# A change to a kernel

A Trainium2 kernel in Tile. Each change is traced through the code before it is run; then its result is given, and at the end why.

## The inputs

From the reference program:

~~~python
kernel_name = 'mk_gnn_ffn_d1_gnn_r8_b6500b'
def setup_inputs(seed: int=0):
    np.random.seed(seed)
    _w = jnp.asarray
    def _rec_inputs():
        import jax
        import jax.numpy as jnp
        _gk = jax.random.key(seed)
        x = -0.0002928 + 1 * jax.random.normal(jax.random.fold_in(_gk, 1), (2048, 256), jnp.float32)
        _s = jax.random.randint(jax.random.fold_in(_gk, 2), (32768,), 0, 2048, jnp.int32)
        _d = jax.random.randint(jax.random.fold_in(_gk, 3), (32768,), 0, 2048, jnp.int32)
        _loop = jnp.arange(2048, dtype=jnp.int32)
        src = jnp.concatenate([_s, _d, _loop])
        dst = jnp.concatenate([_d, _s, _loop])
        _o = jnp.argsort(dst, stable=True)
        src = src[_o]
        dst = dst[_o]
        edge_weight = 0.000469736 + 0.999927 * jax.random.normal(jax.random.fold_in(_gk, 12), (67584,), jnp.float32)
        node_vec1 = jax.random.uniform(jax.random.fold_in(_gk, 13), (2048, 1), jnp.float32, 0.0, 1)
        return (x, src, dst, edge_weight, node_vec1)
    x, src, dst, edge_weight, node_vec1 = _rec_inputs()
    def _L0_gnn_setup():
        import jax, jax.numpy as jnp
        import numpy as np
        IN_FEATURES = 2048
        OUT_FEATURES = 2048
        NNZ = 125000
        BATCH = 256
        key = jax.random.key(seed)
        k1, k2, k3 = jax.random.split(key, 3)
        x = jax.random.normal(k1, (IN_FEATURES, BATCH), dtype=jnp.float32)
        values = jax.random.normal(k2, (NNZ,), dtype=jnp.float32)
        indices = jax.random.randint(k3, (2, NNZ), 0, OUT_FEATURES, dtype=jnp.int64)
        bias = jnp.zeros((OUT_FEATURES, 1), dtype=jnp.float32)
        return {'x': x, 'values': values, 'indices': indices, 'bias': bias}
    _L0_gnn_all = _L0_gnn_setup()
    _L0_gnn_in = {k: v for k, v in _L0_gnn_all.items() if k in ()}
    del _L0_gnn_all
    def _L0_ffn_setup():
        import jax, jax.numpy as jnp
        import numpy as np
        TOP_K = 2
        LN_EPS = 1e-05
        key = jax.random.key(seed)
        ks = jax.random.split(key, 8)
        B, S, D, E, H = (16, 1024, 256, 8, 1024)
        x = jax.random.normal(ks[0], (B, S, D), dtype=jnp.float32)
        Wr = jax.random.normal(ks[1], (D, E), dtype=jnp.float32) * 0.1
        br = jnp.zeros((E,), dtype=jnp.float32)
        ln_g = jnp.ones((E, D), dtype=jnp.float32)
        ln_b = jnp.zeros((E, D), dtype=jnp.float32)
        W1 = jax.random.normal(ks[2], (E, D, H), dtype=jnp.float32) * (1.0 / np.sqrt(D))
        b1 = jnp.zeros((E, H), dtype=jnp.float32)
        W2 = jax.random.normal(ks[3], (E, H, D), dtype=jnp.float32) * (1.0 / np.sqrt(H))
        b2 = jnp.zeros((E, D), dtype=jnp.float32)
        return {'x': x, 'Wr': Wr, 'br': br, 'ln_g': ln_g, 'ln_b': ln_b, 'W1': W1, 'b1': b1, 'W2': W2, 'b2': b2}
    _L0_ffn_all = _L0_ffn_setup()
    _L0_ffn_in = {k: v for k, v in _L0_ffn_all.items() if k in ('Wr', 'br', 'ln_g', 'ln_b', 'W1', 'b1', 'W2', 'b2')}
    del _L0_ffn_all
    return {'x': x, 'src': src, 'dst': dst, 'edge_weight': edge_weight, 'node_vec1': node_vec1, 'L0_ffn_Wr': _L0_ffn_in['Wr'], 'L0_ffn_br': _L0_ffn_in['br'], 'L0_ffn_ln_g': _L0_ffn_in['ln_g'], 'L0_ffn_ln_b': _L0_ffn_in['ln_b'], 'L0_ffn_W1': _L0_ffn_in['W1'], 'L0_ffn_b1': _L0_ffn_in['b1'], 'L0_ffn_W2': _L0_ffn_in['W2'], 'L0_ffn_b2': _L0_ffn_in['b2']}
~~~

## The kernel

This version passes the check below. Parts that the changes do not touch are left out, as marked.

~~~python
from contextlib import ExitStack
import concourse.bass as bass
import concourse.tile as tile
from concourse import mybir
from concourse._compat import with_exitstack
from concourse.bass import ds
from concourse.masks import make_identity
F32 = mybir.dt.float32
BF16 = mybir.dt.bfloat16
F16 = mybir.dt.float16
I32 = mybir.dt.int32
AF = mybir.ActivationFunctionType
OP = mybir.AluOpType
# ... lines 14 to 19 stand in the diff
def kernel_body(
    ctx: ExitStack,
    tc: tile.TileContext,
    x: bass.AP,
    src: bass.AP,
    dst: bass.AP,
    edge_weight: bass.AP,
    node_vec1: bass.AP,
    Wr: bass.AP,
    br: bass.AP,
    ln_g: bass.AP,
    ln_b: bass.AP,
    W1: bass.AP,
    b1: bass.AP,
    W2: bass.AP,
    b2: bass.AP,
    out: bass.AP,
):
    nc = tc.nc
    N, D = x.shape
    NE, _, H = W1.shape
    E = src.shape[0]
    NB = N // P
    EJ = E // P
    KD = D // P
    KH = H // P
    GC = 2
    NG = N // GC
    GQ = NG // P
    RK = NB * GC
# ... lines 50 to 56 stand in the diff
    NF = (2 * N // P + NE - 1) // TT
    NU = NF + NE
    DX = D + NE
    RW = D + 4
    AHEAD = 2
    EARLY = 3
    consts = ctx.enter_context(tc.tile_pool(name="consts", bufs=1))
    small = ctx.enter_context(tc.tile_pool(name="small", bufs=2))
    dram = ctx.enter_context(tc.tile_pool(name="dram", bufs=1, space=DRAM))
    gnn = ctx.enter_context(ExitStack())
    xpool = gnn.enter_context(tc.tile_pool(name="xpool", bufs=1))
    first_i = xpool.tile([P, 1], I32, name="first_i")
    nc.sync.dma_start(first_i, dst.rearrange("(p j) -> p j", p=P)[:, 0:1])
    acc = consts.tile([P, NB, DX], F32, name="acc")
    xv = x.rearrange("(b p) d -> p b d", p=P)
    xn_sb = xpool.tile([P, NB, DX], F32, name="xn_sb")
    for q in range(4):
        s = slice(q * NB // 4, (q + 1) * NB // 4)
        (nc.sync, nc.scalar)[q % 2].dma_start(acc[:, s, :D], xv[:, s, :])
    nv_rows = small.tile([NB, P], F32, name="nv_rows", bufs=1)
    nc.sync.dma_start(nv_rows, node_vec1.rearrange("(b p) o -> b (p o)", p=P))
    b1_rows = small.tile([NE * KH, P], F32, name="b1_rows", bufs=1)
    nc.sync.dma_start(b1_rows, b1.rearrange("e (c p) -> (e c) p", p=P))
    g_rows = small.tile([NE * KD, P], F32, name="g_rows", bufs=1)
    nc.sync.dma_start(g_rows, ln_g.rearrange("e (k p) -> (e k) p", p=P))
    be_rows = small.tile([NE * KD, P], F32, name="be_rows", bufs=1)
    nc.sync.dma_start(be_rows, ln_b.rearrange("e (k p) -> (e k) p", p=P))
    wr_sb = consts.tile([P, KD, NE], F32, name="wr_sb")
    nc.scalar.dma_start(wr_sb, Wr.rearrange("(k p) e -> p k e", p=P))
    br_sb = consts.tile([P, NE], F32, name="br_sb")
    nc.scalar.dma_start(br_sb, bass.AP(tensor=br.tensor, offset=br.offset, ap=[[0, P], [1, NE]]))
    ident = consts.tile([P, P], F32, name="ident")
    make_identity(nc, ident)
    jp = consts.tile([P, P], I32, name="jp")
    nc.gpsimd.iota(jp, pattern=[[1, P]], base=0, channel_multiplier=-1)
    before = consts.tile([P, P], BF16, name="before")
    nc.vector.tensor_scalar(before, jp, 0.0, None, op0=OP.is_gt)
# ... lines 94 to 104 left out
    tok1 = consts.tile([P, NB, 4], F16, name="tok1")
    nc.gpsimd.iota(tok1, pattern=[[P, NB], [0, 4]], base=1, channel_multiplier=1,
                   allow_small_or_imprecise_dtypes=True)
    spare_r = consts.tile([P, TT], F32, name="spare_r")
    nc.gpsimd.iota(spare_r, pattern=[[P, TT]], base=N, channel_multiplier=1,
                   allow_small_or_imprecise_dtypes=True)
    seen = consts.tile([P, NE], F32, name="seen")
    nc.gpsimd.iota(seen, pattern=[[NB, NE]], base=0, channel_multiplier=0,
                   allow_small_or_imprecise_dtypes=True)
    lists = consts.tile([P, P], F32, name="lists")
    slot_e = consts.tile([P, NU], F32, name="slot_e")
    tile_0 = consts.tile([P, TT, NU], F32, name="tile_0")
    slot_i = consts.tile([1, NU + 2], I32, name="slot_i")
    xr_d = dram.tile([N + TS, RW], F32, name="xr_d")
    y_d = dram.tile([N + TS, D], F32, name="y_d")
    cols_d = dram.tile([NE, P, KH + 2 * KD], F32, name="cols_d")
    none = consts.tile([P, RW], F32, name="none")
    nc.vector.memset(none, 0.0)
    nc.vector.memset(none[:, D:D + 2], -1.0)
    iota_b = consts.tile([P, P], BF16, name="iota_b")
    nc.vector.tensor_copy(iota_b, iota_p)
    iota_h = consts.tile([P, P], F16, name="iota_h")
    nc.vector.tensor_copy(iota_h, iota_p)
    col0 = consts.tile([P, GQ], F32, name="col0")
    nc.gpsimd.iota(col0, pattern=[[GC * P, GQ]], base=0, channel_multiplier=GC,
                   allow_small_or_imprecise_dtypes=True)
    col16 = consts.tile([P, GQ], F32, name="col16")
    nc.vector.tensor_scalar(col16, col0, -float(NB), None, op0=OP.mult)
    colm = consts.tile([P, GQ], F32, name="colm")
    nc.vector.tensor_scalar(colm, col0, -1.0, -0.5, op0=OP.mult, op1=OP.add)
    colp = consts.tile([P, GQ], F32, name="colp")
# ... lines 136 to 147 stand in the diff
    used_q = find.tile([P, GQ], F32, name="used_q")
    blk = find.tile([P, GQ], F32, name="blk")
    blk_i = find.tile([P, GQ], I32, name="blk_i")
    mid = find.tile([P, GQ], F32, name="mid")
    at = find.tile([P, GQ], F32, name="at")
    at_i = find.tile([P, GQ], I32, name="at_i")
    def find_blocks(pf, q0, q1):
        less = find.tile([P, GQ, P], F32, name="less")
        l = less[:, q0:q1, :]
        nc.vector.tensor_tensor(l, pf[:, None, :].to_broadcast([P, q1 - q0, P]),
                                col0[:, q0:q1, None].to_broadcast([P, q1 - q0, P]), OP.is_lt)
        nc.vector.tensor_reduce(blk[:, q0:q1], l, AX.X, OP.add)
        nc.vector.tensor_scalar(blk[:, q0:q1], blk[:, q0:q1], -1.0, 0.0, op0=OP.add, op1=OP.max)
        nc.vector.tensor_copy(blk_i[:, q0:q1], blk[:, q0:q1])
        nc.vector.tensor_scalar(mid[:, q0:q1], blk[:, q0:q1], float(EJ), EJ / 2, op0=OP.mult,
                                op1=OP.add)
    def get_run(q):
        runs[q] = find.tile([P, EJ], I32, name="run", bufs=3)
        nc.gpsimd.indirect_dma_start(
            out=runs[q],
            out_offset=None,
            in_=dst.rearrange("(p j) -> p j", p=P),
            in_offset=bass.IndirectOffsetOnAxis(ap=blk_i[:, q:q + 1], axis=0),
        )
    nc.scalar.activation(find.tile([P, 1], F32, name="sign_0"), eps_sb, AF.Sign)
    def count_before(q):
# ... lines 174 to 207 stand in the diff
        cl = prep.tile([P, P], F32, name="cl")
        nc.scalar.activation(cl, d_i, AF.Identity, bias=col16[:, q:q + 1], scale=float(NB))
        b_i = prep.tile([P, P], I32, name="b_i")
        nc.vector.tensor_scalar(b_i, s_i, 7, None, op0=OP.arith_shift_right)
        f = prep.tile([P, 2, P], F32, name="f")
        nc.vector.scalar_tensor_tensor(f[:, 0, :], b_i, -float(P), s_i, op0=OP.mult, op1=OP.add)
# ... lines 214 to 228 stand in the diff
                             accum_out=used_q[:, q:q + 1])
# ... lines 230 to 262 stand in the diff
            pa = ps_a.tile([P, 4, P], F32, name="pa")
            for m in range(4):
# ... lines 265 to 284 stand in the diff
    ads, acs = {}, {}
    ET = mybir.EngineType
    ALL = {ET.DVE, ET.Pool, ET.PE, ET.Activation, ET.SP}
    with tc.manual_schedule(engines=ALL):
        first = find.tile([P, 1], F32, name="first")
        nc.vector.tensor_copy(first, first_i)
        diag = find.tile([P, P], F32, name="diag")
        nc.vector.tensor_scalar(diag, ident, first, None, op0=OP.mult)
        pf = ps_s.tile([P, 2, 512], F32, name="py1")[:, 0, :P]
        nc.tensor.matmul(pf, ones, diag, start=True, stop=True)
        find_blocks(pf, 0, 1)
        get_run(0)
        find_blocks(pf, 1, GQ)
        get_run(1)
        bn = small.tile([P, NB, 6], F32, name="bn", bufs=1)
# ... lines 300 to 351 stand in the diff
                rs = small.tile([P, NB], F32, name="rs", bufs=1)
                nc.vector.reciprocal(rs, sd)
                shift = small.tile([P, NB], F32, name="shift", bufs=1)
# ... lines 355 to 361 stand in the diff
                for rows in (b1_rows, g_rows, be_rows, nv_rows):
                    m = rows.shape[0]
                    nc.tensor.transpose(tr[:, o:o + m], rows, ident[:m, :m])
                    o += m
                for k in range(KD):
                    nc.tensor.matmul(tr[:, nt:nt + NE], ones, wr_sb[:, k, :], start=(k == 0),
                                     stop=(k == KD - 1))
                nc.scalar.copy(cols, tr[:, :nt])
                nv_c = cols[:, NE * (KH + 2 * KD):]
                by_e = consts.tile([P, NE, KH + 2 * KD], F32, name="by_e")
                o = 0
                for lo, m in ((0, KH), (KH, KD), (KH + KD, KD)):
                    nc.vector.tensor_copy(by_e[:, :, lo:lo + m],
                                          cols[:, o:o + NE * m].rearrange("p (e n) -> p e n", n=m))
                    o += NE * m
                nc.sync.dma_start(cols_d.rearrange("e p c -> p e c"), by_e)
                wc = consts.tile([P, KD, NE], F32, name="wc")
# ... lines 379 to 390 stand in the diff
                        nc.tensor.matmul(pl[:, 0, b * NE:(b + 1) * NE], xT[:, 2 * b + k, :],
# ... lines 392 to 399 stand in the diff
                    for k in range(KD):
                        nc.tensor.transpose(pt[:, 2 * b + k, :],
# ... lines 402 to 409 stand in the diff
                less_m = small.tile([P, NB], F32, name="less_m", bufs=1)
                nc.vector.scalar_tensor_tensor(less_m, mv[:, :, 0], -1.0, nv_c, op0=OP.mult,
                                               op1=OP.subtract)
                nc.vector.tensor_tensor(acc[:, :, D:], xn_sb[:, :, D:],
                                        sd[:, :, None].to_broadcast([P, NB, NE]), OP.mult)
                nc.sync.dma_start(xr_d[N:, :].rearrange("(t p) c -> p t c", p=P),
                                  none[:, None, :].to_broadcast([P, TT, RW]))
                nc.sync.dma_start(y_d[N:, :].rearrange("(t p) d -> p t d", p=P),
                                  none[:, None, :D].to_broadcast([P, TT, D]))
            if n == NH - 3:
# ... lines 420 to 426 stand in the diff
            add(*p)
        late = []
    edges.close()
    _, (n_used,) = nc.values_load_multi_w_load_instructions(
        used_i, min_val=0, max_val=E,
# ... lines 432 to 438 stand in the diff
        for b in range(NB):
            nc.vector.tensor_scalar(acc[:, b, :D], acc[:, b, :D], nv_c[:, b:b + 1], None,
# ... lines 441 to 448 stand in the diff
        ) as ps_any:
            off = anyp.tile([P, NB], F32, name="off", bufs=1)
            nc.gpsimd.iota(off, pattern=[[-P, NB]], base=0, channel_multiplier=0,
                           allow_small_or_imprecise_dtypes=True)
            with tc.For_i(0, E // P, 1) as t:
                cells = []
                for name, a, dt in (("s_t", src, I32), ("d_t", dst, I32),
                                    ("w_t", edge_weight, F32)):
                    cell = anyp.tile([P, 1], dt, name=name)
                    nc.sync.dma_start(cell, by_tile(a)[ds(t, 1)].rearrange("t p o -> (t p) o"))
                    cells.append(cell)
                s_t, d_t, w_t = cells
                g = anyp.tile([P, DX], F32, name="g")
                nc.gpsimd.indirect_dma_start(
                    out=g,
                    out_offset=None,
                    in_=xn_d[:, :],
                    in_offset=bass.IndirectOffsetOnAxis(ap=d_t, axis=0),
                )
                s_f = anyp.tile([P, 1], F32, name="s_f")
                nc.vector.tensor_copy(s_f, s_t)
                s_b = anyp.tile([P, NB], F32, name="s_b")
                nc.vector.tensor_scalar(s_b, off, s_f, None, op0=OP.add)
                for b in range(NB):
                    hot = anyp.tile([P, P], F32, name="hot")
                    nc.vector.tensor_scalar(hot, iota_p, s_b[:, b:b + 1], w_t, op0=OP.is_equal,
                                            op1=OP.mult)
                    ps = ps_any.tile([P, DX], F32, name="ps")
                    nc.tensor.matmul(ps, hot, g, start=True, stop=True)
                    nc.vector.tensor_add(acc[:, b, :], acc[:, b, :], ps)
    right = lambda name, bufs, **k: ctx.enter_context(
        tc.tile_pool(name=name, bufs=bufs, side="right", reuse_waits="tile", **k))
# ... lines 481 to 483 left out
    ps_x = ctx.enter_context(tc.tile_pool(name="ps_x", bufs=1, side="right", space=PSUM))
    ps_r = ctx.enter_context(tc.tile_pool(name="ps_r", bufs=1, side="right", space=PSUM))
    route_s = ctx.enter_context(ExitStack())
    route = route_s.enter_context(
        tc.tile_pool(name="route", bufs=2, side="right", reuse_waits="tile"))
# ... lines 489 to 503 left out
        def __init__(self, i, n, set_, to, head_, early=False):
            self.i, self.n, self.set, self.to, self.head, self.early = i, n, set_, to, head_, early
    sets = [new_set(wpool, i) for i in range(AHEAD + 1)]
    tos = [wpool.tile([P, TT], I32, name=f"to_i{i}") for i in range(AHEAD + 7)]
    heads = [new_head(wpool, i) for i in range(2)]
    LAST = 2
    FIRST = SURE - LAST
    numbers = list(range(FIRST - EARLY)) + list(range(SURE - EARLY, NF))
    numbers = list(range(EARLY)) + numbers
    whole = [Slot(k, TT, i % len(sets), i % (AHEAD + 2), i % 2, i < EARLY)
             for i, k in enumerate(numbers)]
# ... lines 515 to 517 left out
    with tc.manual_schedule(engines=ALL - {ET.Pool}):
# ... lines 519 to 521 left out
        squares = route.tile([P, NB], F32, name="squares", bufs=1)
# ... lines 523 to 528 left out
        def wide(s, t):
            return t[:, :, None].to_broadcast(s["full"])
# ... lines 531 to 535 left out
        def scales(s):
            b0 = s["b"]
# ... lines 538 to 540 left out
            nc.vector.tensor_mul(ms, less_m[:, b0:b0 + s["n"]], r[:, 1, :])
            s["rec"] = rec = route.tile([P, s["n"], RW], F32, name=f"rec{s['i']}", bufs=1)
            for j in range(s["n"]):
                nc.scalar.activation(rec[:, j, :D], acc[:, b0 + j, :D], AF.Identity,
                                     bias=ms[:, j:j + 1], scale=r[:, 1, j:j + 1])
            nc.sync.dma_start(y_d[:N, :].rearrange("(b p) d -> p b d", p=P)[:, b0:b0 + s["n"], :],
                              acc[:, b0:b0 + s["n"], :D])
        def logits(s):
            s["z"] = z = route.tile(s["full"], F32, name=f"z{s['i']}", bufs=1)
            nc.vector.tensor_mul(z, acc[:, s["b"]:s["b"] + s["n"], D:], wide(s, s["r"][:, 0, :]))
            nc.vector.tensor_add(z, z, br_sb[:, None, :].to_broadcast(s["full"]))
            s["top"] = route.tile([P, 2, s["n"]], F32, name=f"top{s['i']}", bufs=1)
            s["hit"] = route.tile([P, s["n"], 2, NE], F32, name=f"hit{s['i']}", bufs=1)
        def best(s, i):
            top, hit, rec, z = s["top"], s["hit"], s["rec"], s["z"]
            io = iota_p[:, None, :NE].to_broadcast(s["full"])
# ... lines 557 to 559 left out
            nc.vector.scalar_tensor_tensor(other, other, float(NE), io, op0=OP.mult, op1=OP.add)
            nc.vector.tensor_reduce(rec[:, :, D + i], other, AX.X, OP.min)
            nc.vector.tensor_tensor(hit[:, :, i, :], io,
                                    rec[:, :, D + i:D + i + 1].to_broadcast(s["full"]), OP.is_equal)
            if i == 0:
                nc.vector.scalar_tensor_tensor(z, hit[:, :, 0, :], -3.0e38, z, op0=OP.mult,
                                               op1=OP.add)
        def count(s):
# ... lines 568 to 574 left out
            nc.vector.tensor_reduce(more, sel.rearrange("p b e -> p e b"), AX.X, OP.add)
# ... lines 576 to 578 left out
        def sum_counts(s):
# ... lines 580 to 582 left out
            nc.tensor.matmul(pc, ones_b, seen_b[:, None, :].to_broadcast(s["full"]), start=False,
# ... lines 584 to 594 left out
        def set_shares(s):
            e, rec = s["odds"], s["rec"]
            both = route.tile([P, s["n"]], F32, name=f"both{s['i']}", bufs=1)
            nc.vector.tensor_scalar(both, e, 1.0, None, op0=OP.add)
# ... lines 599 to 602 left out
        def places(s):
            at_e = route.tile([P, s["n"], 2, NE], F32, name=f"at_e{s['i']}", bufs=1)
            nc.vector.tensor_tensor(at_e, s["hit"],
                                    s["pc"][:, :, None, :].to_broadcast([P, s["n"], 2, NE]), OP.mult)
            place = route.tile([P, s["n"] * 2], F32, name=f"place{s['i']}", bufs=1)
            nc.vector.tensor_reduce(place, at_e.rearrange("p b i e -> p (b i) e"), AX.X, OP.add)
            place_i = route.tile([P, s["n"] * 2], I32, name=f"place_i{s['i']}", bufs=1)
            nc.vector.tensor_copy(place_i, place)
            spots_i = route.tile([P, 2, s["n"] * 2], I32, name=f"spots_i{s['i']}", bufs=1)
# ... lines 612 to 614 left out
            nc.vector.tensor_copy(spots, spots_i[:, :, :, None].to_broadcast([P, 2, s["n"] * 2, 2]))
        def enlist(s):
# ... lines 617 to 619 left out
            each = iota_h[:, None, :].rearrange("p o (a t) -> p o a t", t=2).to_broadcast(hot)
            in_lo = route.tile([P, 2 * NA, P], F16, name="in_lo", bufs=1)[:, :n, :]
            nc.vector.tensor_tensor(split(in_lo), s["spots"][:, 0, :, None, :].to_broadcast(hot),
                                    each, OP.is_equal)
            in_hi = route.tile([P, 2 * NA, P], F16, name="in_hi", bufs=1)[:, :n, :]
            nc.vector.tensor_tensor(split(in_hi), s["spots"][:, 1, :, None, :].to_broadcast(hot),
                                    each, OP.is_equal)
            tk = tok1[:, s["b"]:s["b"] + s["n"], :].rearrange("p b (i t) -> p (b i) t", t=2)
            nc.vector.tensor_tensor(split(in_hi), split(in_hi), tk[:, :, None, :].to_broadcast(hot),
                                    OP.mult)
# ... lines 630 to 636 left out
        def choose(s):
            pos = route.tile([P, NA], F32, name="pos", bufs=1)
            nc.vector.scalar_tensor_tensor(pos, s["pc"][:, :, 0], 1.0, s["sel"][:, :, 0],
                                           op0=OP.add, op1=OP.mult)
            for h in range(2):
                j = slice(h * NA // 2, (h + 1) * NA // 2)
                n = [P, NA // 2, TS]
                nc.vector.tensor_tensor(chosen[:, j, :], pos[:, j, None].to_broadcast(n),
                                        place1[:, None, :].to_broadcast(n), OP.is_equal)
# ... lines 646 to 653 left out
        def early(ps):
# ... lines 655 to 657 left out
            nc.vector.tensor_tensor(
                tk, listed[:, 0, :].rearrange("p (e t) -> p e t", e=NE)[:, :EARLY, :TT],
                flags[:, 1:1 + EARLY, None].to_broadcast([P, EARLY, TT]), OP.mult)
            to = route.tile([P, EARLY, TT], F32, name="to_0", bufs=1)
            nc.vector.scalar_tensor_tensor(to, tk, 0.5,
                                           spare_r[:, None, :].to_broadcast([P, EARLY, TT]),
                                           op0=OP.is_lt, op1=OP.mult)
            for u in (1, 0, 2):
                nc.vector.scalar_tensor_tensor(tos[whole[u].to], tk[:, u, :], -1.0, to[:, u, :],
                                               op0=OP.add, op1=OP.max)
                get_rows(whole[u], n=NA * P)
            nc.scalar.copy(lists_0, listed[:, 0, :])
        def slots(ps):
            small_t = lambda name, dt=F32: route.tile([P, NE], dt, name=name, bufs=1)
            flag = flags[:, 1:1 + NE]
            tiles_i = small_t("tiles_i", I32)
            nc.vector.tensor_tensor(tiles_i, ps, over, OP.add)
            nc.vector.tensor_scalar(tiles_i, tiles_i, 7, None, op0=OP.arith_shift_right)
            odd_i = small_t("odd_i", I32)
# ... lines 677 to 683 left out
            nc.vector.scalar_tensor_tensor(n_of[:, 0, :], even, 0.5, flag, op0=OP.mult,
                                           op1=OP.subtract)
# ... lines 686 to 689 left out
            nc.vector.tensor_scalar(skip[:, 0, :], skip[:, 0, :], float(TT), float(NB),
                                    op0=OP.mult, op1=OP.add)
            nc.vector.tensor_sub(skip[:, 1, :NE - 1], tiles[:, 1:NE], tiles[:, :NE - 1])
            nc.vector.scalar_tensor_tensor(skip[:, 1, :NE - 1], skip[:, 1, :NE - 1], float(NB),
                                           n_of[:, 1, :NE - 1], op0=OP.add, op1=OP.subtract)
            past = route.tile([P, NU, NE - 1], F32, name="past", bufs=1)
            spans = ((0, slice(0, NF)), (1, slice(NF, NU)))
            for i, r in spans:
                n = [P, r.stop - r.start, NE - 1]
                nc.vector.tensor_tensor_scan(upto[:, i, :], ones[:, :NE], n_of[:, i, :], 0.0,
                                             op0=OP.mult, op1=OP.add)
                nc.vector.tensor_tensor(
                    past[:, r, :], iota_p[:, :n[1], None].to_broadcast(n),
                    upto[:, i, None, :NE - 1].to_broadcast(n), OP.is_ge)
            nc.vector.tensor_reduce(slot_e, past, AX.X, OP.add)
            nc.vector.tensor_copy(slot_i[:, :NU], slot_e[0:1, :])
            nc.vector.tensor_copy(slot_i[:, NU:], upto[0:1, :, NE - 1])
            for i, r in spans:
                n = [P, r.stop - r.start, NE - 1]
                nc.vector.tensor_tensor(past[:, r, :], past[:, r, :],
                                        skip[:, i, None, :NE - 1].to_broadcast(n), OP.mult)
            skipped = route.tile([P, NU], F32, name="skipped", bufs=1)
            nc.vector.tensor_reduce(skipped, past, AX.X, OP.add)
            nc.vector.scalar_tensor_tensor(skipped[:, :NF], flag[:, :1].to_broadcast([P, NF]),
                                           float(TT), skipped[:, :NF], op0=OP.mult, op1=OP.add)
            nc.vector.scalar_tensor_tensor(skipped[:, NF:], tiles[:, :1].to_broadcast([P, NE]),
                                           -1.0, skipped[:, NF:], op0=OP.add, op1=OP.add)
            nc.vector.tensor_tensor(tile_0, tile_0,
                                    skipped[:, None, :].to_broadcast([P, TT, NU]), OP.add)
# ... lines 719 to 734 left out
        def get_weights(s, e1, e2, e3, e4):
            xs, w1, w2, ec, b2r = sets[s.set]
            nc.sync.dma_start(ec, e2.rearrange("o p c -> p (o c)"))
            nc.sync.dma_start(w1, e1.rearrange("o (k p) h -> p (o k) h", p=P))
            nc.sync.dma_start(w2, e3.rearrange("o (c p) d -> p (o c) d", p=P))
            nc.sync.dma_start(b2r, e4.to_broadcast([P, D]))
        def get_rows(s, into=None, rows=None, n=N + TS):
            for t in range(s.n):
                nc.gpsimd.indirect_dma_start(
                    out=(sets[s.set][0] if into is None else into)[:, t, :],
                    out_offset=None,
                    in_=(xr_d if rows is None else rows)[:n, :],
                    in_offset=bass.IndirectOffsetOnAxis(ap=tos[s.to][:, t:t + 1], axis=0),
# ... lines 748 to 753 left out
        def load_rows(s):
            tk = slotp.tile([P, TT], F32, name="tk")
            for t in range(s.n):
                pick = slotp.tile([P, P], F32, name="pick", bufs=1)
                nc.vector.scalar_tensor_tensor(pick, iota_p, tile_0[:, t, s.i:s.i + 1], lists,
                                               op0=OP.is_equal, op1=OP.mult,
                                               accum_out=tk[:, t:t + 1])
            to = slotp.tile([P, TT], F32, name="to")
            nc.vector.scalar_tensor_tensor(to[:, :s.n], tk[:, :s.n], 0.5, spare_r[:, :s.n],
                                           op0=OP.is_lt, op1=OP.mult)
            nc.vector.scalar_tensor_tensor(tos[s.to][:, :s.n], tk[:, :s.n], -1.0, to[:, :s.n],
                                           op0=OP.add, op1=OP.max)
# ... lines 766 to 778 left out
        def scale_rows(s, pt):
            ec = sets[s.set][3]
            xeT = heads[s.head][0]
            for k in range(KD):
                nc.vector.tensor_scalar(xeT[:, k, :], pt[:, k, :s.n * P], ec[:, KH + k:KH + k + 1],
                                        ec[:, KH + KD + k:KH + KD + k + 1],
                                        op0=OP.mult, op1=OP.add)
        def set_weights(s):
            xs, w1, w2, ec, b2r = sets[s.set]
# ... lines 788 to 793 left out
            nc.vector.tensor_reduce(wt, wr, AX.X, OP.add)
            for t in range(s.n):
                nc.scalar.activation(b2w[:, t, :], b2r, AF.Copy, scale=wt[:, t:t + 1])
        def layer_1(s, between={}):
            xs, w1, w2, ec, b2r = sets[s.set]
            xeT = heads[s.head][0]
            hT = slotp.tile([P, KH, TS], F32, name="hT")
            for c in range(KH):
                if c in between:
                    between[c]()
# ... lines 804 to 810 left out
        def layer_2(s, hT, put, between={}):
            w2 = sets[s.set][2]
            xeT, wt, b2w = heads[s.head]
            for t in range(s.n):
                if t in between:
                    between[t]()
                py = ps_y.tile([P, D], F32, name="py")
                for c in range(KH):
                    nc.tensor.matmul(py, hT[:, c, t * P:(t + 1) * P], w2[:, c, :],
                                     start=(c == 0), stop=(c == KH - 1))
                ys = slotp.tile([P, D], F32, name="ys")
                nc.vector.scalar_tensor_tensor(ys, py, wt[:, t:t + 1], b2w[:, t, :], op0=OP.mult,
                                               op1=OP.add)
                put(s, t, ys)
        def put_y(s, t, ys):
            st = nc.gpsimd.indirect_dma_start(
                out=y_d[:, :],
                out_offset=bass.IndirectOffsetOnAxis(ap=tos[s.to][:, t:t + 1], axis=0),
                in_=ys,
                in_offset=None,
                compute_op=OP.add,
            )
            group = f"slot{s.early}{s.i}"
            tc.declare_no_dep(st.ins, group=group, reason="rows are unique in a slot")
            tc.add_to_no_dep_group(group, st.ins)
        def put_out(s, t, ys):
            st = nc.gpsimd.indirect_dma_start(
                out=out,
                out_offset=bass.IndirectOffsetOnAxis(ap=tos[s.to][:, t:t + 1], axis=0),
                in_=ys,
                in_offset=None,
                bounds_check=N - 1,
                oob_is_err=False,
            )
            tc.declare_no_dep(st.ins, group=f"last{s.i}", reason="rows are unique in a slot")
            tc.add_to_no_dep_group(f"last{s.i}", st.ins)
        def run_slot(s, nxt, more=(), between={}, put=put_y):
            for m in more:
                m()
            hT = layer_1(s)
            if nxt is not None:
                head(nxt)
            layer_2(s, hT, put, between)
        def later(load, *slots):
            return [lambda s=s: load(s) for s in slots]
        for u in range(EARLY):
            nc.vector.tensor_copy(sets[u][0], none[:, None, :].to_broadcast([P, TT, RW]))
            get_weights(whole[u], W1[u:u + 1], cols_d[u:u + 1], W2[u:u + 1], b2[u:u + 1])
# ... lines 859 to 868 stand in the diff
            if p == NA // 2 - 1:
                roots(first_b)
                scales(first_b)
                logits(first_b)
                best(first_b, 0)
            elif p == NA // 2:
                best(first_b, 1)
                count(first_b)
                sum_counts(first_b)
                shares(first_b)
                nc.scalar.activation(warm, eps_sb, AF.Sqrt)
            elif p == NA // 2 + 1:
                choose(first_b)
        gnn.close()
        ps_h = ctx.enter_context(tc.tile_pool(name="ps_h", bufs=3, space=PSUM))
        ps_y = ctx.enter_context(tc.tile_pool(name="ps_y", bufs=2, space=PSUM))
        set_shares(first_b)
        places(first_b)
        roots(last_b)
        enlist(first_b)
        pt = choose_rows(first_b)
        scale_rows(whole[0], pt)
        list_rows(first_b)
        hT = layer_1(whole[0])
        early(first_b["all"])
        scales(last_b)
        logits(last_b)
# ... lines 896 to 908 left out
        nc.vector.tensor_tensor(lists, listed[:, 1, :], lists_0, OP.add)
        _, offs = nc.values_load_multi_w_load_instructions(
            slot_i[0:1, :NU], engines=[mybir.EngineType.SP], min_val=0, max_val=NE - 1,
            skip_runtime_bounds_check_because="a count of at most NE - 1 ends",
# ... lines 913 to 918 left out
        more_w = ctx.enter_context(tc.tile_pool(name="more_w", bufs=1, reuse_waits="tile"))
# ... lines 920 to 925 left out
        for u in range(3, FIRST):
            more = later(load_slot if u + 2 <= FIRST else load_rows, whole[u + 2])
            more += later(load_slot, *{4: halves[:1], 5: halves[1:2], 7: final[:1], 8: final[1:]}.get(u, []))
            also = {FIRST - 2: halves[0], FIRST - 1: final[0]}.get(u)
            run_slot(whole[u], whole[u + 1], more, {1: lambda: head(also)} if also else {})
    _, (n_whole, n_half) = nc.values_load_multi_w_load_instructions(
        slot_i[0:1, NU:NU + 2], min_val=0, max_val=NF,
        skip_runtime_bounds_check_because="the sums of the experts' slots",
    )
    with ExitStack() as nest:
        for u in range(FIRST, len(whole)):
            nest.enter_context(tc.If(n_whole > whole[u].i))
# ... lines 938 to 941 left out
    with ExitStack() as nest:
        for u, s in enumerate(halves):
            nest.enter_context(tc.If(n_half > s.i - NF))
# ... lines 945 to 949 left out
    with tc.manual_schedule(engines=ALL - {ET.Pool}):
# ... lines 951 to 953 left out
        for i, s in enumerate(final):
# ... lines 955 to 961 left out
_INS = ["x", "src", "dst", "edge_weight", "node_vec1", "L0_ffn_Wr", "L0_ffn_br", "L0_ffn_ln_g",
        "L0_ffn_ln_b", "L0_ffn_W1", "L0_ffn_b1", "L0_ffn_W2", "L0_ffn_b2"]
def kernel(**inputs):
# ... lines 965 to 969 left out
    for name in _INS:
        a = np.ascontiguousarray(inputs[name])
        arrays[f"in_{name}"] = a
        args.append(nc.dram_tensor(f"in_{name}", a.shape, mybir.dt.from_np(a.dtype),
                                   kind="ExternalInput").ap())
    args.append(nc.dram_tensor("out_0", (2048, 256), F32, kind="ExternalOutput").ap())
# ... lines 976 to 979 left out
~~~

## The check

Each version is built for the chip and then run in the instruction-level simulator with its race detector on. The run must end, and the outputs must be finite and agree with the reference within bounds. A version can fail by a data race, a semaphore race, a deadlock, NaN or inf, wrong values, a read of memory that it has not written, or a refusal by the build. The simulator fills memory that was never written with NaN and refuses most reads of bytes that still belong to an earlier tile. Tile gives a tile its slot at its first write; tiles of one tag take their slots in the order in which the code first writes them, while other ready work may be reordered; a deadlock over slots is found when the kernel is built. The race detector takes semaphore waits and drains, with what follows from them, as order. Queue order serves between TensorE's matmuls and transposes, except in the row-tile case below; on another engine it does not order a compute instruction's write after an earlier compute instruction's read, whatever the distance. It also counts as data races, when nothing orders them, two engines on one PSUM bank and 32-partition quadrant, reads included; two matmuls from different row tiles of one tiling mode into one bank and quadrant; and two Pool instructions in which different Q7 cores both read or both write the same 16 partitions, the cores being counted from each operand's start partition. A wait on an engine's compute instruction covers its earlier compute instructions. Most reads of SBUF or PSUM bytes last written under another tensor's name are refused, padding included.

## Change 1, to the kernel above

~~~diff
--- before.py
+++ after.py
@@ -14,6 +14,7 @@
 AX = mybir.AxisListType
 PSUM = bass.MemoryType.PSUM
 DRAM = bass.MemoryType.DRAM
+WAITS = mybir.DependencyInfo(mybir.DependencyClass.Sync, mybir.DependencyReason.DATA)
 P = 128
 EPS = 1e-5
 @with_exitstack
@@ -50,7 +51,7 @@
     GB = P // GC
     GH = GB // 2
     QP = P // RK
-    CB = 4
+    CS = (2, 3, 4, 4, 3)
     TS = 256
     TT = TS // P
     SURE = (2 * N // P - NE) // TT
@@ -136,12 +137,17 @@
     nc.vector.tensor_scalar(colp, col0, 1.0, -0.5, op0=OP.mult, op1=OP.add)
     c15 = consts.tile([P, 1], F32, name="c15")
     nc.vector.memset(c15, 1.5)
-    cols_1 = gnn.enter_context(tc.tile_pool(name="cols_1", bufs=CB))
+    cols_1 = gnn.enter_context(tc.tile_pool(name="cols_1", bufs=max(CS)))
     ps_s = gnn.enter_context(tc.tile_pool(name="ps_s", bufs=2, space=PSUM))
     edges = gnn.enter_context(ExitStack())
-    cols_0 = edges.enter_context(tc.tile_pool(name="cols_0", bufs=CB))
+    cols_0 = edges.enter_context(tc.tile_pool(name="cols_0", bufs=max(CS)))
+    groups = [range(sum(CS[:g]), sum(CS[:g + 1])) for g in range(len(CS))]
+    pool_of = {cb: (cols_1, cols_0)[g % 2] for g, cbs in enumerate(groups) for cb in cbs}
     pool = lambda name, bufs, **k: edges.enter_context(tc.tile_pool(name=name, bufs=bufs, **k))
     find = pool("find", 1)
+    iota_w = pool("ps_i", 1, space=PSUM).tile([P, 512], F32, name="iota_t")[:, :P // 2]
+    nc.vector.tensor_copy(iota_w, iota_b.bitcast(F32))
+    iota_t = iota_w.bitcast(BF16)
     one_d = lambda t: t.rearrange("(e o) -> e o", o=1)
     wins = [None] * GQ
     runs = [None] * GQ
@@ -174,34 +180,35 @@
         sign = find.tile([P, EJ], BF16, name="sign")
         nc.scalar.activation(sign, runs[q], AF.Sign, bias=colp[:, q:q + 1], scale=-1.0,
                              accum_out=at[:, q:q + 1])
-    def get_win(q):
+    def get_at(q):
         a = at[:, q:q + 1]
         nc.vector.scalar_tensor_tensor(a, a, 0.5, mid[:, q:q + 1], op0=OP.mult, op1=OP.add)
         nc.vector.tensor_scalar(at_i[:, q:q + 1], a, float(E - P), None, op0=OP.min)
         wins[q] = []
-        for name, t, dt in (("s", src, I32), ("d", dst, I32), ("w", edge_weight, F32)):
-            w = find.tile([P, P], dt, name=f"win_{name}", bufs=3)
-            nc.gpsimd.indirect_dma_start(
-                out=w,
-                out_offset=None,
-                in_=one_d(t),
-                in_offset=bass.IndirectOffsetOnAxis(ap=at_i[:, q:q + 1], axis=0),
-            )
-            wins[q].append(w)
+    def get_win(q):
+        name, t, dt = (("s", src, I32), ("d", dst, I32), ("w", edge_weight, F32))[len(wins[q])]
+        w = find.tile([P, P], dt, name=f"win_{name}", bufs=3)
+        nc.gpsimd.indirect_dma_start(
+            out=w,
+            out_offset=None,
+            in_=one_d(t),
+            in_offset=bass.IndirectOffsetOnAxis(ap=at_i[:, q:q + 1], axis=0),
+        )
+        wins[q].append(w)
     def block_stats(bn, mv, t, blocks):
         for b in blocks:
             nc.vector.bn_stats(bn[:, b, :], t[:, b, :D])
             nc.vector.bn_aggr(mv[:, b, :], bn[:, b, :])
     prep = pool("prep", 2)
     keys = pool("keys", 3)
-    hotl = pool("hotl", 2)
-    hotr = pool("hotr", 2)
+    hotl = pool("hotl", 3)
+    hotr = pool("hotr", 3)
     rowsp = pool("rowsp", 3)
-    ps_k = pool("ps_k", 1, space=PSUM)
     ps_a = pool("ps_a", 3, space=PSUM)
     two = lambda t, g, n: t[:, g * GH:(g + 1) * GH, None, :].to_broadcast([P, GH, n // 2, 2])
-    pair = lambda n: iota_b[:, None, :n].rearrange("p o (n t) -> p o n t", t=2) \
+    pair = lambda n: iota_t[:, None, :n].rearrange("p o (n t) -> p o n t", t=2) \
                                         .to_broadcast([P, GH, n // 2, 2])
+    by_half = lambda t: t.rearrange("p (h g) -> p h g", g=GH)
     parts = {}
     def keys_of(q):
         s_i, d_i, _ = wins[q]
@@ -214,15 +221,18 @@
         nc.vector.tensor_tensor(f[:, 1, :], cl, b_i, OP.add)
         return f
     def turn_keys(q, f):
-        pk = ps_k.tile([P, 3, P], F32, name="pk")
+        pk = ps_a.tile([P, 4, P], F32, name="pa")
         for i in range(2):
             nc.tensor.transpose(pk[:, i, :], f[:, i, :], ident)
         nc.tensor.transpose(pk[:, 2, :], wins[q][2], ident)
-        w2 = keys.tile([P, P, 3, 2], BF16, name="w2")
+        w2 = keys.tile([P, P // GH, 3, GH, 2], BF16, name="w2")
         k2 = keys.tile([P, 2, P, 2], BF16, name="k2")
-        for i, t in ((0, k2[:, 0]), (2, w2[:, :, 0, :]), (1, k2[:, 1])):
-            nc.scalar.copy(t, pk[:, i, :, None].to_broadcast([P, P, 2]))
-        parts[q] = (k2, w2, pk[:, 2, :])
+        for i, t in ((0, k2[:, 0]), (2, w2[:, :, 0]), (1, k2[:, 1])):
+            nc.scalar.copy(t, (by_half(pk[:, i]) if i == 2 else pk[:, i])[..., None]
+                           .to_broadcast(t.shape))
+        rest = prep.tile([P, P], F32, name="r0")
+        nc.scalar.copy(rest, pk[:, 2, :])
+        parts[q] = (k2, w2, rest)
         own = prep.tile([P, P], F32, name="own")
         nc.scalar.activation(own, wins[q][1], AF.Abs, bias=colm[:, q:q + 1], scale=1.0)
         nc.scalar.activation(own, own, AF.Relu, bias=c15, scale=-1.0,
@@ -230,33 +240,35 @@
     def next_part(q, i):
         k2, w2, rest = parts[q]
         r = prep.tile([P, P], F32, name=f"r{i}")
-        nc.vector.tensor_tensor(r, rest, w2[:, :, i - 1, 0], OP.subtract)
-        nc.scalar.copy(w2[:, :, i, :], r[:, :, None].to_broadcast([P, P, 2]))
+        nc.vector.tensor_tensor(by_half(r), by_half(rest), w2[:, :, i - 1, :, 0], OP.subtract)
+        nc.scalar.copy(w2[:, :, i], by_half(r)[..., None].to_broadcast([P, P // GH, GH, 2]))
         parts[q] = (k2, w2, r)
-    def make_hots(n, between=None):
+    def make_hots(n, *between, ahead=None):
         k2, w2, _ = parts[n // 4]
         g = n % 4
         hl = hotl.tile([P, GH, P], BF16, name="hl")
         nc.vector.tensor_tensor(hl.rearrange("p g (n t) -> p g n t", t=2),
                                 two(k2[:, 0], g, P), pair(P), OP.is_equal)
-        if between:
-            between[0]()
         eq = hotr.tile([P, GH, RK], BF16, name="eq")
         nc.vector.tensor_tensor(eq.rearrange("p g (n t) -> p g n t", t=2),
                                 two(k2[:, 1], g, RK), pair(RK), OP.is_equal)
-        if between:
-            between[1]()
-        hr = hotr.tile([P, GH, 3, RK], BF16, name="hr")
-        w = w2[:, g * GH:(g + 1) * GH].rearrange("p g i t -> p (g i) t")
-        nc.vector.tensor_tensor(
-            hr.rearrange("p g i (n t) -> p (g i) n t", t=2),
-            eq[:, :, None, :].to_broadcast([P, GH, 3, RK]),
-            w[:, :, None, :].to_broadcast([P, GH * 3, RK // 2, 2]), OP.mult)
+        for b in between:
+            b()
+        hr = hotr.tile([P, 3, GH, RK], BF16, name="hr")
+        def times(engine, i0, i1):
+            return engine.tensor_tensor(
+                hr[:, i0:i1].rearrange("p i g (n t) -> p (i g) n t", t=2),
+                eq[:, None, :, :].to_broadcast([P, i1 - i0, GH, RK]),
+                w2[:, g, i0:i1].rearrange("p i g t -> p (i g) t")[:, :, None, :]
+                .to_broadcast([P, (i1 - i0) * GH, RK // 2, 2]), OP.mult)
+        v = times(nc.vector, 0, 2)
+        third = times(nc.gpsimd, 2, 3)
+        tc.add_manual_dep(third.ins, v.ins.name, WAITS, reason="beside one-hots of rows")
         return hl, hr
     def make_cols(n, hl, hr):
         cb, h = n // 2, n % 2
         if h == 0:
-            ads[cb] = dram.tile([P, NB, P], F32, name="ad", bufs=CB)
+            ads[cb] = dram.tile([P, NB, P], F32, name="ad", bufs=4)
         ad_v = ads[cb].rearrange("(m j) b r -> (j b) m r", m=GB // QP)
         ar = rowsp.tile([P, GH // QP, P], F32, name="ar")
         for m0 in range(0, GH // QP, 4):
@@ -265,20 +277,20 @@
                 for i in range(3):
                     for j in range(QP):
                         g = (m0 + m) * QP + j
-                        nc.tensor.matmul(pa[j * RK:(j + 1) * RK, m, :], hr[:, g, i, :],
+                        nc.tensor.matmul(pa[j * RK:(j + 1) * RK, m, :], hr[:, i, g, :],
                                          hl[:, g, :], start=(i == 0), stop=(i == 2),
                                          tile_position=(0, j * RK))
             nc.scalar.copy(ar[:, m0:m0 + 4, :], pa)
         nc.sync.dma_start(ad_v[:, h * GH // QP:(h + 1) * GH // QP, :], ar)
         if h == 1:
-            acs[cb] = (cols_0, cols_1)[cb // CB % 2].tile([P, NB, P], F32, name="ac")
+            acs[cb] = pool_of[cb].tile([P, NB, P], F32, name="ac")
             nc.sync.dma_start(acs[cb], ads[cb])
-    def dense(g, b):
+    def dense(cbs, b):
         pa = ps_s.tile([P, 2, 512], F32, name="py1")
         for i in range(2):
-            for c in range(CB):
-                nc.tensor.matmul(pa[:, i, :DX], acs[g * CB + c][:, b + i, :],
-                                 xn_sb[:, g * CB + c, :], start=(c == 0), stop=(c == CB - 1))
+            for c in cbs:
+                nc.tensor.matmul(pa[:, i, :DX], acs[c][:, b + i, :], xn_sb[:, c, :],
+                                 start=(c == cbs[0]), stop=(c == cbs[-1]))
         return b, pa
     def add(b, pa):
         nc.vector.tensor_add(acc[:, b:b + 2, :], acc[:, b:b + 2, :], pa[:, :, :DX])
@@ -300,52 +312,62 @@
         mv = small.tile([P, NB, 2], F32, name="mv", bufs=1)
         block_stats(bn, mv, acc, range(0, 6))
         count_before(0)
-        get_win(0)
+        get_at(0)
+        for _ in range(3):
+            get_win(0)
         block_stats(bn, mv, acc, range(6, 9))
         count_before(1)
-        get_win(1)
+        get_at(1)
+        for _ in range(3):
+            get_win(1)
         get_run(2)
         get_run(3)
         block_stats(bn, mv, acc, range(9, 12))
         turn_keys(0, keys_of(0))
         block_stats(bn, mv, acc, range(12, 15))
-        f1 = []
-        def rest():
-            next_part(0, 2)
-            f1.append(keys_of(1))
-        hots = {0: make_hots(0, (lambda: next_part(0, 1), rest))}
+        count_before(2)
+        hots = {0: make_hots(0, lambda: next_part(0, 2), ahead=lambda: next_part(0, 1))}
+        todo = [(cbs, b) for cbs in groups for b in range(0, NB, 2)]
+        budget = 0
         late = []
         NH = 2 * NB
         for n in range(NH):
             q = n // 4
+            f = []
+            also = []
+            if n == 0:
+                also.append(lambda: f.append((1, keys_of(1))))
+            if n % 4 == 0 and q + 2 < GQ:
+                also.append(lambda: get_at(q + 2))
+            elif n % 4 == 1 and q + 1 < GQ:
+                also.append(lambda: next_part(q + 1, 1))
+            elif n % 4 == 2 and q + 1 < GQ:
+                also.append(lambda: next_part(q + 1, 2))
+            elif n % 4 == 3 and q + 2 < GQ:
+                also.append(lambda: f.append((q + 2, keys_of(q + 2))))
             if n + 1 < NH:
-                hots[n + 1] = make_hots(n + 1)
-            f = None
-            if n % 4 == 0 and q + 1 < GQ:
-                if q + 2 < GQ:
-                    count_before(q + 2)
-            elif n % 4 == 1 and q + 1 < GQ:
-                if q + 2 < GQ:
-                    get_win(q + 2)
-                    if q + 4 < GQ:
-                        get_run(q + 4)
-                next_part(q + 1, 1)
-            elif n % 4 == 2 and q + 1 < GQ:
-                next_part(q + 1, 2)
-            elif n % 4 == 3 and q + 2 < GQ:
-                f = keys_of(q + 2)
+                hots[n + 1] = make_hots(n + 1, *also)
+            if n % 4 < 3 and q + 2 < GQ:
+                get_win(q + 2)
+            elif n % 4 == 3 and q + 3 < GQ:
+                count_before(q + 3)
+                if q + 4 < GQ:
+                    get_run(q + 4)
             for p in late:
                 add(*p)
             late = []
             make_cols(n, *hots.pop(n))
-            g, k = divmod(n - 2 * CB - 1, 2 * CB)
-            if g >= 0 and k < 2 * CB - 1:
-                for b in range(2 * k, 2 * k + (4 if k == 2 * CB - 2 else 2), 2):
-                    late.append(dense(g, b))
-            if f is not None:
-                turn_keys(q + 2, f)
+            if n >= 9:
+                budget += 4
+            while len(todo) > NB // 2 and (budget >= len(todo[0][0]) or n == NH - 1):
+                cbs, b = todo.pop(0)
+                budget -= len(cbs)
+                if len(late) == 2:
+                    add(*late.pop(0))
+                late.append(dense(cbs, b))
+            for p in f:
+                turn_keys(*p)
             if n == 0:
-                turn_keys(1, f1.pop())
                 block_stats(bn, mv, acc, range(15, NB))
                 sd = small.tile([P, NB], F32, name="sd", bufs=1)
                 nc.scalar.activation(sd, mv[:, :, 1], AF.Sqrt, bias=eps_sb, scale=1.0)
@@ -355,7 +377,7 @@
                 nc.vector.scalar_tensor_tensor(shift, mv[:, :, 0], -1.0, rs, op0=OP.mult,
                                                op1=OP.mult)
             if n == 1:
-                tr = ps_k.tile([P, 3, P], F32, name="pk").rearrange("p a b -> p (a b)")
+                tr = ps_a.tile([P, 4, P], F32, name="pa").rearrange("p a b -> p (a b)")
                 nt = NE * KH + 2 * NE * KD + NB
                 cols = consts.tile([P, nt], F32, name="cols")
                 o = 0
@@ -379,12 +401,12 @@
                 nc.vector.scalar_tensor_tensor(
                     wc, tr[:, None, nt:nt + NE].to_broadcast([P, KD, NE]), -1.0 / D, wr_sb,
                     op0=OP.mult, op1=OP.add)
-            if 2 <= n < 6:
-                for b in range(4 * (n - 2), 4 * (n - 1)):
+            if 1 <= n < 5:
+                for b in range(4 * (n - 1), 4 * n):
                     nc.scalar.activation(xn_sb[:, b, :D], acc[:, b, :D], AF.Identity,
                                          bias=shift[:, b:b + 1], scale=rs[:, b:b + 1])
-            if 4 <= n < 8:
-                b0 = 4 * (n - 4)
+            if 3 <= n < 7:
+                b0 = 4 * (n - 3)
                 pl = ps_s.tile([P, 2, 512], F32, name="py1")
                 for b in range(4):
                     for k in range(KD):
@@ -392,8 +414,8 @@
                                          wc[:, k, :], start=(k == 0), stop=(k == KD - 1))
                 nc.scalar.copy(xn_sb[:, b0:b0 + 4, D:],
                                pl[:, 0, :4 * NE].rearrange("p (b e) -> p b e", e=NE))
-            if 3 <= n < 7:
-                b0 = 4 * (n - 3)
+            if 2 <= n < 6:
+                b0 = 4 * (n - 2)
                 pt = ps_s.tile([P, 2, 512], F32, name="py1").rearrange("p a (b r) -> p (a b) r",
                                                                        r=P)
                 for b in range(4):
@@ -402,8 +424,8 @@
                                             xn_sb[:, b0 + b, k * P:(k + 1) * P], ident)
                 xT = rowsp.tile([P, GH // QP, P], F32, name="ar")
                 nc.scalar.copy(xT, pt)
-            if 6 <= n < 10:
-                for b in range(4 * (n - 6), 4 * (n - 5)):
+            if 5 <= n < 9:
+                for b in range(4 * (n - 5), 4 * (n - 4)):
                     nc.scalar.activation(acc[:, b, :D], acc[:, b, :D], AF.Identity,
                                          bias=nv_c[:, b:b + 1], scale=1.0)
             if n == 8:
@@ -420,7 +442,7 @@
                 used = small.tile([P, 1], F32, name="used", bufs=1)
                 nc.vector.tensor_reduce(used, used_q, AX.X, OP.add)
                 used_i = small.tile([1, 1], I32, name="used_i", bufs=1)
-                pu = ps_k.tile([P, 3, P], F32, name="pk")[:, 0, :1]
+                pu = ps_a.tile([P, 4, P], F32, name="pa")[:, 0, :1]
                 nc.tensor.matmul(pu, ones, used, start=True, stop=True)
                 nc.vector.tensor_copy(used_i, pu[0:1, :])
         for p in late:
@@ -432,7 +454,6 @@
         skip_runtime_bounds_check_because="a count of edges",
     )
     xn_d = dram.tile([N, DX], F32, name="xn_d")
-    last_g = NB // CB - 1
     with tc.If(n_used < E):
         nc.sync.dma_start(xn_d.rearrange("(b p) d -> p b d", p=P), xn_sb)
         nc.sync.dma_start(acc[:, :, :D], xv)
@@ -441,8 +462,8 @@
                                     op0=OP.add)
         nc.vector.tensor_tensor(acc[:, :, D:], xn_sb[:, :, D:],
                                 sd[:, :, None].to_broadcast([P, NB, NE]), OP.mult)
-        for c in range(CB):
-            nc.vector.memset(acs[last_g * CB + c], 0.0)
+        for c in groups[-1]:
+            nc.vector.memset(acs[c], 0.0)
         by_tile = lambda t: t.rearrange("(t p o) -> t p o", p=P, o=1)
         with tc.tile_pool(name="any", bufs=2) as anyp, tc.tile_pool(
             name="ps_any", bufs=2, space=PSUM
@@ -859,10 +880,10 @@
         NP = NB // 2
         first_b, last_b = batch(0, 0, NA), batch(1, NA, NB - NA)
         warm = route.tile([P, 1], F32, name="warm", bufs=1)
-        late.append(dense(last_g, 0))
+        late.append(dense(groups[-1], 0))
         for p in range(NP):
             if p + 1 < NP:
-                late.append(dense(last_g, 2 * p + 2))
+                late.append(dense(groups[-1], 2 * p + 2))
             add(*late.pop(0))
             square(2 * p)
             square(2 * p + 1)
~~~

### Trace

1. The diff, in order.
 - `WAITS`: a Sync/DATA dependency constant.
 - `CB = 4` becomes `CS = (2, 3, 4, 4, 3)`. `groups` and `pool_of` place the `ac` tiles in `cols_1`/`cols_0`, four buffers each.
 - `ps_i`: a new one-bank PSUM pool holding `iota_w`/`iota_t`.
 - `get_win` is split into `get_at` and a one-DMA `get_win`.
 - `hotl`/`hotr` go to 3 buffers. `ps_k` goes, and its users take `ps_a` tag `pa`. `by_half` is new.
 - `turn_keys`: `w2` becomes `[P, 4, 3, GH, 2]`, and `rest` is copied to SBUF tile `r0`.
 - `next_part`: new indexing.
 - `make_hots(n, *between, ahead=None)`: new callback form; `hr` becomes `[P, 3, GH, RK]`, its third part made on Pool, plus a manual dependency.
 - `make_cols`: indices. `dense(cbs, b)`: range lists.
 - Main loop: a new order for `count_before`, `get_at`, `get_win`, `next_part`, a budget for `dense`, and stages moved one trip earlier.
 - Tail: `groups[-1]` replaces `last_g`.

2. PSUM space. `ps_s` holds two tiles of `[P, 2, 512]` F32, 2 banks each, so 4. `ps_a` has 3 one-bank tiles and `ps_i` has 1: 8 in all. The former `ps_k` bank pays for `ps_i`. The total is exactly 8 and fits.

3. Is the PSUM iota legal and exact? `nc.vector.tensor_copy(iota_w, iota_b.bitcast(F32))` writes 64 fp32 words per partition. Each word's high half is an odd integer in bf16 (0x3F80 for 1), so every word is a normal fp32 and the copy keeps its bits. The write has a 4-byte dtype, as the Trainium skill's PSUM page requires, and the bf16 read is allowed there. The other input, `k2`, is in SBUF, so each compare has only one PSUM tensor input. Only VectorE touches that bank. Closed.

4. The sizes: N=2048, NB=16, GC=2, GQ=8, RK=32, QP=4, GB=64, GH=32, P // GH = 4. `w2[:, g, i0:i1]` with g in 0..3 is legal, and `(i g)` merges in both `w2` and `hr`. `make_cols` reads `hr[:, i, g, :]`, which matches. Shapes close.

5. The Pool product. `times(nc.gpsimd, 2, 3)` reads `eq` and `w2` and writes `hr[:, 2:3]`, all SBUF tiles with all partitions from 0. Each Q7 core keeps its own partitions. VectorE writes `hr[:, 0:2]`, disjoint bytes. The `w2` write by ScalarE and the `eq` write by VectorE precede in program order and are tracked by Tile. The added edge names `v`, issued earlier, so it makes no cycle if it means "third after v".

6. The prologue with q=0. `get_at(0)` sets `wins[0] = []`, and three `get_win(0)` calls take indices 0, 1, 2 by `len(wins[q])`. `turn_keys(0, keys_of(0))` then writes through `for i, t in ((0, k2[:, 0]), (2, w2[:, :, 0]), (1, k2[:, 1]))`. Of `w2` only part 0 is written. `parts[0] = (k2, w2, r0)`. Parts 1 and 2 must come from `next_part(0, 1)` and `next_part(0, 2)`.

7. Where do these two run? The call is `hots = {0: make_hots(0, lambda: next_part(0, 2), ahead=lambda: next_part(0, 1))}`. Inside `make_hots`, in order: `hl` and its compare, `eq` and its compare, `for b in between: b()`, then `hr`, `v`, `third`, the dependency and the return. `between` holds only the lambda for part 2. Does any line use `ahead`? The whole body is in the diff without a gap from the `def` to `return hl, hr`, apart from the unchanged lines it shows as context, and `ahead` occurs only in the signature. The lambda for `next_part(0, 1)` is stored in an argument and never called.

8. Can the main loop supply it? At n=0 `also` gets `keys_of(1)` and `get_at(2)`. At n=1, `next_part(q + 1, 1)` is with q=0, so for q=1. At n=5 it is q=2. The index is always q+1, so q=0 is never served. No printed line runs `next_part(0, 1)`.

9. The consequence. `next_part(0, 2)` executes `nc.vector.tensor_tensor(by_half(r), by_half(rest), w2[:, :, i - 1, :, 0], OP.subtract)` with i=2, reading `w2[:, :, 1, :, 0]`. This is the first `w2` tile of pool `keys`, a pool opened before any pool has closed, so its slot is new and not a reused one. Part 1 has no writer. The read takes never-written bytes, filled with NaN. Afterwards `v` for n=0 reads `w2[:, 0, 0:2]`, again including part 1. This occurs on every schedule, as the order is manual and nothing else writes these bytes.

10. The rest of the loop. For q=1: `keys_of(1)` and `turn_keys(1)` at n=0, parts 1 and 2 at n=1 and n=2, `make_hots(4)` at n=3. In order. For q=2: `count_before(2)` in the prologue, `get_at(2)` at n=0, `get_win(2)` at n=0, 1, 2, `keys_of(2)` at n=3. `count_before(3)` is at n=3, `get_at(3)` at n=4. `runs` has 3 buffers, and run 4 at n=3 reuses run 1's slot, already counted. Closed.

11. Slots of `ac`. `cols_1` is written in the order 0, 1, 5, 6, 7, 8, 13, 14, 15. Budget 4 per trip from n=9 finishes group 0 (cost 16) at n=12, group 1 (24) at n=18, group 2 (32) at n=26. cb=7 at n=15 needs slot 0, free since n=12. cb=13 at n=27 needs cb=5's slot, free since n=26. `cols_0`: cb=10 at n=21 needs cb=2's slot, free since n=18. Group 3 starts at n=27, after cb=12 at n=25, and is flushed at n=31 by `n == NH - 1`; 8 entries of group 4 stay for the tail. `late` never exceeds 2, matching `ps_s`. No slot cycle.

12. Moved stages. Normalisation runs at n=1..4, transposes at 2..5, logits at 3..6, the `nv_c` bias on `acc` at 5..8. `nv_c` is made at n=1, and the first add to `acc` comes at n=10. Closed.

13. Weighing. The single certain fault is the dropped `ahead` callback. It is met in the prologue, before any `make_cols`. The first event is the read of unwritten bytes of `w2`. The forecast is a failure by a read of memory never written, with NaN as the other possible name for the same event.

Verdict before the run: it reads memory that it has not written, or goes out of bounds (chance of passing: 2 in 100).

### Result

The version read memory that it had not written, or went out of bounds.

~~~text
RuntimeError: Attempt to read data for sbuf tensor w2_283 (id: 66) accessed memory that's uninitialized
~~~

## Trying a fix

Steps 7 to 9 found this fault: the message's `w2_283` (id 66) is the SBUF tile `w2` of `turn_keys`, whose part 1 has no writer for q=0. The repair must call `ahead` before `next_part(0, 2)` reads that part.

~~~diff
--- before.py
+++ after.py
@@ -250,4 +250,6 @@
         nc.vector.tensor_tensor(hl.rearrange("p g (n t) -> p g n t", t=2),
                                 two(k2[:, 0], g, P), pair(P), OP.is_equal)
+        if ahead is not None:
+            ahead()
         eq = hotr.tile([P, GH, RK], BF16, name="eq")
         nc.vector.tensor_tensor(eq.rearrange("p g (n t) -> p g n t", t=2),
~~~

Part 1 for q=0 is now written between the two compares, before `between` runs part 2, and `parts[0]` passes `r1` on as the next `rest`. The order is that of later q. The call adds one use of `prep` tag `r1`, whose two buffers suffice, and `keys` holds the same tile. The main risk is a second fault after the prologue, such as a race round the Pool product, that the early stop hid. Chance of passing: 85 in 100.

The patched version passed the check.

The pass confirms that the one missing call was the fault met in the prologue, and that no later fault stops the check. The patch cures it: the callback runs where `between[0]()` ran before the change. It gives up no part of the change, and the printed code shows no other unused callback. The pass proves neither the Pool product nor the other hunks one by one, and the patched version was not run on a chip.

## Why change 1 failed

The deciding rule comes from the check: most reads of bytes that were never written are refused, this VectorE subtract's among them. Before the change, `between[0]()` ran part 1 ahead of `rest`, which ran part 2, so the only writer of part 1 came first.

A chip would be harmed as well (not run): part 1 would hold whatever SBUF held, and it and part 2 would enter `hr` and the matmuls for the first four values of `n`.

The trace in hindsight. The forecast was right, and by the real cause. Steps 7 to 9 decided it and hold: the parameter stands "only in the signature", the loop serves q+1, and the subtract reads part 1. The result settles the missing writer. The PSUM iota, the Pool product, its manual dependency and the new `ac` groups also stand in the patched version, so the pass settles them together, for the check alone.

To carry over. When a change adds a callback parameter that carries the only write of some bytes, find the line in the callee that calls it, and check that this line comes before the first read; a loop that serves index q+1 does not cover index 0.
